# A change to a kernel

A Trainium2 kernel in Tile. Each change is traced through the code before it is run; then its result is given, and at the end why.

## The inputs

From the reference program:

~~~python
kernel_name = 'mk_conv_attn_hybrid_d2_conv_nhwc96_b0d37e'
~~~

The reference program's inputs, by name, type and shape:

~~~text
x: float32 [4, 64, 64, 96]
L0_conv_ln_gamma: float32 [96]
L0_conv_ln_beta: float32 [96]
L0_conv_W_in: float32 [96, 4896]
L0_conv_b_in: float32 [4896]
L0_conv_W_out: float32 [96, 96]
L0_conv_b_out: float32 [96]
L1_attn_Wqkv: float32 [96, 288]
L1_attn_bqkv: float32 [288]
L1_attn_Wff: float32 [96, 96]
L1_attn_bff: float32 [96]
L1_ffn_W1: float32 [384, 96]
L1_ffn_b1: float32 [384]
L1_ffn_W2: float32 [96, 384]
L1_ffn_b2: float32 [96]
~~~

## The kernel

This version passes the check below.

~~~python
from contextlib import ExitStack
import concourse.bass as bass
import concourse.tile as tile
from concourse import mybir
from concourse.masks import make_identity
from concourse._compat import with_exitstack
F32 = mybir.dt.float32
F32R = mybir.dt.float32r
F16 = mybir.dt.float16
F8 = mybir.dt.float8e5
AF = mybir.ActivationFunctionType
ALU = mybir.AluOpType
AX = mybir.AxisListType
P = 128
B, H, W, C = 4, 64, 64, 96
L = H * W
S = 16
CA = C + 1
J = 4
TC = P * J
NCH = L // TC
N = B * NCH
NCG = C // 32
NSH = S // 4
NT = NCG * NSH
G = 32
GR = C // G
HEADS = 6
D = C // HEADS
HID = 4 * C
NK = HID // P
A0, B0, C0 = 3 * C, 3 * C + C * S, 3 * C + 2 * C * S
FRONT = -22
GN0, GN_EVERY = 22, 6
FFN0 = 15
XBUFS = 2 * NCH + 5
DRAIN_EVERY = 2
@with_exitstack
def conv_attn_hybrid_kernel(
    ctx: ExitStack,
    tc: tile.TileContext,
    x: bass.AP,
    ln_gamma: bass.AP,
    ln_beta: bass.AP,
    w_in: bass.AP,
    b_in: bass.AP,
    w_out: bass.AP,
    b_out: bass.AP,
    wqkv: bass.AP,
    bqkv: bass.AP,
    wff: bass.AP,
    bff: bass.AP,
    w1: bass.AP,
    b1: bass.AP,
    w2: bass.AP,
    b2: bass.AP,
    out: bass.AP,
):
    nc = tc.nc
    PSUM = bass.MemoryType.PSUM
    ctx.enter_context(tc.manual_schedule())
    const = ctx.enter_context(tc.tile_pool(name="const", bufs=1))
    big = ctx.enter_context(tc.tile_pool(name="big", bufs=2))
    work = ctx.enter_context(tc.tile_pool(name="work", bufs=2))
    small = ctx.enter_context(tc.tile_pool(name="small", bufs=4))
    psum = ctx.enter_context(tc.tile_pool(name="psum", bufs=1, space=PSUM))
    BANKS = {"A": 2, "B": 1, "C": 1, "Y": 1, "M": 2, "G": 1}
    def bank(tag, shape, name):
        return psum.tile(shape, F32, tag=tag, name=name, bufs=BANKS[tag])
    x_v = x.rearrange("b h w c -> b (h w c)").rearrange(
        "b (i j p c) -> b i p j c", i=NCH, p=P, j=J
    )
    out_v = out.rearrange("b h w c -> b (h w c)").rearrange(
        "b (i j p c) -> b i p j c", i=NCH, p=P, j=J
    )
    xt = {}
    def load_x(b, i):
        t = big.tile([P, J, C], F32, tag="x", name=f"x_{b}_{i}", bufs=XBUFS)
        nc.sync.dma_start(t, x_v[b, i])
        xt[b, i] = t
    for i in range(NCH):
        load_x(0, i)
    gam = const.tile([C, 1], F32, name="gam")
    nc.scalar.dma_start(gam, ln_gamma.unsqueeze(1))
    bet = const.tile([C, 1], F32, name="bet")
    nc.scalar.dma_start(bet, ln_beta.unsqueeze(1))
    raw0 = big.tile([C, A0], F32, tag="x", name="raw0", bufs=XBUFS)
    nc.scalar.dma_start(raw0, w_in[:, 0:A0])
    raws, brows = {}, {}
    for k, c0 in enumerate((B0, A0, C0)):
        for cg in range(NCG):
            t = big.tile([C, 32 * S], F32, tag="xat", name=f"raw{k}{cg}", bufs=NCH + 2)
            n0 = c0 + cg * 32 * S
            nc.scalar.dma_start(t, w_in[:, n0 : n0 + 32 * S])
            raws[k, cg] = t
        brows[k] = work.tile([NCG, 32 * S], F32, tag="ch", name=f"brow{k}", bufs=6)
        nc.scalar.dma_start(
            brows[k], b_in[c0 : c0 + C * S].rearrange("(g n) -> g n", g=NCG)
        )
    b_dug = const.tile([C, 3], F32, name="b_dug")
    for k in range(3):
        nc.scalar.dma_start(b_dug[:, k : k + 1], b_in[k * C : (k + 1) * C].unsqueeze(1))
    ident = const.tile([P, P], F32, name="ident")
    make_identity(nc, ident)
    ones = const.tile([P, P], F32, name="ones")
    nc.gpsimd.memset(ones, 1.0)
    def blocks(name, heads, width, value):
        t = const.tile([C, heads, width], F32, name=name)
        nc.gpsimd.memset(t, value)
        nc.gpsimd.affine_select(
            out=t, in_=t, compare_op=ALU.is_ge, fill=0.0, base=0,
            pattern=[[-width, heads], [0, width]], channel_multiplier=1,
        )
        nc.gpsimd.affine_select(
            out=t, in_=t, compare_op=ALU.is_ge, fill=0.0, base=width - 1,
            pattern=[[width, heads], [0, width]], channel_multiplier=-1,
        )
        return t.rearrange("p h d -> p (h d)")
    third = blocks("third", G, GR, 1.0 / GR)
    mhalf = const.tile([P, J], F32, name="mhalf")
    nc.gpsimd.memset(mhalf, -0.5)
    def split_high(dst, src):
        nc.scalar.copy(dst[0:C, 0], src)
    def split_low(dst, src, engine):
        engine.tensor_tensor(dst[0:C, 1], src, dst[0:C, 0].bitcast(F32), ALU.subtract)
    def split_copies(dst):
        v = dst.bitcast(F32)
        nc.sync.dma_start(v[C:P, 0], v[64:C, 0])
        nc.sync.dma_start(v[C:P, 1], v[64:C, 1])
        nc.sync.dma_start(v[0:64, 2], v[0:64, 0])
        nc.sync.dma_start(v[64:P, 2], v[0:64, 1])
    def split_rows(xs, xl, lo):
        nc.sync.dma_start(xl[0:64, :].bitcast(F32), lo[0:64, :].bitcast(F32))
        nc.sync.dma_start(xl[64:P, :].bitcast(F32), lo[0:64, :].bitcast(F32))
        nc.sync.dma_start(xs[C:P, :].bitcast(F32), lo[64:C, :].bitcast(F32))
    def project(ps, wt, split):
        xs, xl = split
        for n, mv in enumerate((xs, xs, xl)):
            nc.tensor.matmul(ps, lhsT=wt[:, n], rhs=mv, start=(n == 0), stop=(n == 2))
    bets = const.tile([P, 2], F32R, name="bets")
    betl = const.tile([P, 2], F32R, name="betl")
    betlo = const.tile([C, 2], F32R, name="betlo")
    nc.scalar.copy(bets[0:C, :], bet.to_broadcast([C, 2]))
    nc.gpsimd.tensor_tensor(
        betlo, bet.to_broadcast([C, 2]), bets[0:C, :].bitcast(F32), ALU.subtract
    )
    split_rows(bets, betl, betlo)
    w_dug = const.tile([P, 3, 3 * C], F32R, name="w_dug")
    split_high(w_dug, raw0)
    split_low(w_dug, raw0, nc.gpsimd)
    split_copies(w_dug)
    w_bac = [const.tile([P, 3, NCG, NSH * P], F32R, name=f"w_{k}") for k in range(3)]
    b_bac = const.tile([P, 3, NCG, NSH], F32, name="b_bac")
    def cols(k, cg):
        return (
            w_bac[k][:, :, cg].rearrange("k n (s c) -> k n s c", s=S),
            raws[k, cg].rearrange("k (c s) -> k s c", s=S),
        )
    def high(k):
        for cg in range(NCG):
            split_high(*cols(k, cg))
    def low(k, engine):
        for cg in range(NCG):
            split_low(*cols(k, cg), engine)
        split_copies(w_bac[k].rearrange("k n g c -> k n (g c)"))
    def bias_dug():
        ps = bank("Y", [C, 3, 2], "dug_ps")
        for k in range(3):
            project(ps[:, k], w_dug[:, :, k * C : (k + 1) * C], (bets, betl))
        nc.vector.tensor_tensor(b_dug, b_dug, ps[:, :, 0], ALU.add)
    betd = []
    for nm, t in (("s", bets), ("l", betl)):
        m = const.tile([P, NCG, 4], F32R, name=f"betd_{nm}")
        nc.gpsimd.memset(m.bitcast(F32), 0.0)
        for cg in range(NCG):
            nc.gpsimd.tensor_copy(m[:, cg, cg : cg + 1], t[:, 0:1].bitcast(F32))
        betd.append(m)
    def bias(k):
        ps = bank("Y", [4, NSH * P], f"bias_ps{k}")
        for cg in range(NCG):
            for n, t in enumerate((betd[0], betd[0], betd[1])):
                nc.tensor.matmul(
                    ps, lhsT=t[:, cg, :], rhs=w_bac[k][:, n, cg],
                    start=(cg == 0 and n == 0), stop=(cg == NCG - 1 and n == 2),
                )
        row = work.tile([NCG, NSH * P], F32, tag="ch", name=f"bias{k}", bufs=6)
        nc.vector.tensor_tensor(
            row.rearrange("g (s c) -> g s c", s=S),
            ps[0:NCG].rearrange("g (s c) -> g s c", s=S),
            brows[k].rearrange("g (c s) -> g s c", s=S), ALU.add,
        )
        t_ps = bank("C", [P, NSH, NCG], f"biast_ps{k}")
        for sh in range(NSH):
            nc.tensor.transpose(
                t_ps[:, sh, :], row[:, sh * P : (sh + 1) * P], ident[:NCG, :NCG]
            )
        nc.vector.tensor_copy(b_bac[:, k], t_ps.rearrange("p h g -> p g h"))
    w_o = const.tile([CA, C], F32, name="w_o")
    nc.scalar.dma_start(w_o[0:C, :], w_out)
    nc.scalar.dma_start(w_o[C:CA, :], b_out.unsqueeze(0))
    w_qkv = const.tile([CA, 3 * C], F32, name="w_qkv")
    nc.scalar.dma_start(w_qkv[0:C, :], wqkv)
    nc.scalar.dma_start(w_qkv[C:CA, :], bqkv.unsqueeze(0))
    w_ff = const.tile([C, C], F32, name="w_ff")
    nc.scalar.dma_start(w_ff, wff)
    w_qt = const.tile([CA, CA], F32, name="w_qt")
    kvff = const.tile([CA, C], F32, name="kvff")
    nc.scalar.dma_start(kvff[C:CA, :], bff.unsqueeze(0))
    w1_q = const.tile([C, HID], F8, name="w1_q")
    w2_q = const.tile([P, NK, C], F8, name="w2_q")
    b1_q = const.tile([P, NK], F32, name="b1_q")
    b2_q = const.tile([P, C], F32, name="b2_q")
    w1_sb = big.tile([P, NK, C], F32, tag="x", name="w1_sb", bufs=XBUFS)
    nc.scalar.dma_start(w1_sb, w1.rearrange("(m p) k -> p m k", p=P))
    w2_sb = big.tile([C, HID], F32, tag="x", name="w2_sb", bufs=XBUFS)
    nc.scalar.dma_start(w2_sb, w2)
    b1_sb = big.tile([NK, P], F32, tag="x", name="b1_sb", bufs=XBUFS)
    nc.scalar.dma_start(b1_sb, b1.rearrange("(m p) -> m p", p=P))
    b2_sb = big.tile([P, C], F32, tag="x", name="b2_sb", bufs=XBUFS)
    nc.scalar.dma_start(b2_sb, b2.partition_broadcast(P))
    def weights_attention():
        nc.gpsimd.memset(w_qt[C:CA, :], 0.0)
        nc.gpsimd.memset(w_qt[C:CA, C:CA], 1.0)
        ps = bank("Y", [C, CA], "wq_ps")
        nc.tensor.transpose(ps, w_qkv[:, 0:C], ident[:CA, :CA])
        nc.vector.tensor_copy(w_qt[0:C, :], ps)
    def weights_ffn1():
        ps = bank("Y", [C, HID], "w1_ps")
        for m in range(NK):
            nc.tensor.transpose(ps[:, m * P : (m + 1) * P], w1_sb[:, m, :], ident)
        nc.vector.tensor_copy(w1_q, ps, saturate=False)
    def weights_ffn2():
        ps = bank("Y", [P, NK, C], "w2_ps")
        for m in range(NK):
            nc.tensor.transpose(ps[:, m, :], w2_sb[:, m * P : (m + 1) * P], ident[:C, :C])
        nc.vector.tensor_copy(w2_q, ps, saturate=False)
    def weights_bias():
        ps = bank("Y", [P, NK], "b1_ps")
        nc.tensor.transpose(ps, b1_sb, ident[:NK, :NK])
        b1_8 = small.tile([P, NK], F8, tag="b1_8", name="b1_8", bufs=1)
        nc.vector.tensor_copy(b1_8, ps, saturate=False)
        nc.vector.tensor_copy(b1_q, b1_8)
        b2_8 = small.tile([P, C], F8, tag="b2_8", name="b2_8", bufs=1)
        nc.vector.tensor_copy(b2_8, b2_sb, saturate=False)
        nc.vector.tensor_copy(b2_q, b2_8)
    yg = const.tile([CA, TC], F32, name="yg")
    nc.gpsimd.memset(yg[C:CA, :], 1.0)
    xa_t = []
    for r in range(2):
        t = const.tile([P, J, CA], F32, tag=f"xa{r}", name=f"xa{r}")
        nc.gpsimd.memset(t[:, :, C:CA], 1.0)
        xa_t.append(t)
    fold = const.tile([P, 32], F32, name="fold")
    hmask = []
    def late_constants():
        nc.gpsimd.tensor_tensor(fold, ident[:, 0:32], ident[:, 32:64], ALU.add)
        nc.gpsimd.tensor_tensor(fold, fold, ident[:, 64:96], ALU.add)
        nc.gpsimd.tensor_tensor(fold, fold, ident[:, 96:128], ALU.add)
        hmask.append(blocks("hmask", HEADS, D, D ** -0.5))
    gram_ps = bank("G", [CA, CA], "gram")
    nc.vector.memset(gram_ps, 0.0)
    def rsqrt(dst, var, eps):
        nc.gpsimd.tensor_scalar(dst, var, eps, None, ALU.add)
        nc.gpsimd.tensor_tensor(dst, dst, mhalf[:, : dst.shape[1]], ALU.pow)
    class LayerNorm:
        def __init__(self, eps, nm):
            self.eps, self.nm = eps, nm
        def stats(self, src):
            st = small.tile([P, J, 6], F32, tag="st", name=f"st_{self.nm}")
            self.mv = small.tile([P, J, 2], F32, tag="mv", name=f"mv_{self.nm}")
            for j in range(J):
                nc.vector.bn_stats(st[:, j, :], src[:, j, :])
            for j in range(J):
                nc.vector.bn_aggr(self.mv[:, j, :], st[:, j, :])
        def rstd(self):
            self.r = small.tile([P, J], F32, tag="rstd", name=f"rstd_{self.nm}")
            rsqrt(self.r, self.mv[:, :, 1], self.eps)
        def apply(self, dst, src):
            nmr = small.tile([P, J], F32, tag="nmr", name=f"nmr_{self.nm}")
            nc.vector.scalar_tensor_tensor(
                nmr, self.mv[:, :, 0], -1.0, self.r, ALU.mult, ALU.mult
            )
            for j in range(J):
                nc.scalar.activation(
                    dst[:, j, 0:C], src[:, j, :], AF.Identity,
                    bias=nmr[:, j : j + 1], scale=self.r[:, j : j + 1],
                )
        def apply_vector(self, dst, src):
            for j in range(J):
                nc.vector.tensor_scalar(
                    dst[:, j, 0:C], src[:, j, :], self.mv[:, j, 0:1], self.r[:, j : j + 1],
                    ALU.subtract, ALU.mult,
                )
    gn = {}
    def flat(t):
        return t.rearrange("p j c -> p (j c)")
    steps = {}
    def at(step, fn, *args):
        steps.setdefault(step, []).append((fn, args))
    class GroupNorm:
        def __init__(self, b):
            self.b = b
            self.mv = small.tile([C, 2], F32, tag="gmv", name=f"gmv_{b}", bufs=2)
        def transpose(self, n, tag):
            self.ps = bank(tag, [C, TC], f"gx_ps_{self.b}_{n}")
            for j in range(J):
                nc.tensor.transpose(
                    self.ps[:, j * P : (j + 1) * P], xt[self.b, n][:, j, :], ident
                )
        def stats(self, n):
            if n == 0:
                self.st = small.tile([C, NCH, 6], F32, tag="gst", name="gst_0", bufs=1)
            nc.vector.bn_stats(self.st[:, n, :], self.ps)
        def aggregate(self):
            nc.vector.bn_aggr(self.mv, self.st)
        def first(self):
            self.transpose(0, "B")
            t = small.tile([C, 1], F32, tag="gc", name=f"gc_{self.b}", bufs=2)
            nc.scalar.activation(self.ps, self.ps, AF.Copy, accum_out=t)
            self.c = small.tile([C, 1], F32, tag="gmc", name=f"gmc_{self.b}", bufs=2)
            nc.scalar.activation(self.c, t, AF.Copy, scale=-1.0 / TC)
            self.s = small.tile([C, 2, NCH], F32, tag="gsq", name=f"gsq_{self.b}", bufs=2)
        def sums(self, n):
            self.transpose(n, "B")
            for k, fn in enumerate((AF.Identity, AF.Square)):
                nc.scalar.activation(
                    self.ps, self.ps, fn, bias=self.c if k == 0 else 0.0,
                    accum_out=self.s[:, k, n : n + 1],
                )
        def moments(self):
            t = small.tile([C, 2], F32, tag="gt", name=f"gt_{self.b}", bufs=2)
            nc.vector.tensor_reduce(t, self.s, AX.X, ALU.add)
            nc.vector.tensor_scalar_mul(t, t, 1.0 / L)
            nc.vector.tensor_tensor(self.mv[:, 0:1], t[:, 0:1], self.c, ALU.subtract)
            nc.vector.tensor_tensor(t[:, 0:1], t[:, 0:1], t[:, 0:1], ALU.mult)
            nc.vector.tensor_tensor(self.mv[:, 1:2], t[:, 1:2], t[:, 0:1], ALU.subtract)
        def mean(self):
            ps = bank("M", [C, 2], f"gm_ps_{self.b}")
            nc.tensor.matmul(ps[:, 0:1], lhsT=third, rhs=self.mv[:, 0:1], start=True, stop=True)
            self.m = small.tile([C, 2], F32, tag="gm", name=f"gm_{self.b}", bufs=2)
            nc.vector.tensor_copy(self.m[:, 0:1], ps[:, 0:1])
            w = small.tile([C, 1], F32, tag="gw", name=f"gw_{self.b}", bufs=2)
            nc.vector.tensor_tensor(w, self.mv[:, 0:1], self.m[:, 0:1], ALU.subtract)
            nc.vector.scalar_tensor_tensor(
                w, w, w, self.mv[:, 1:2], ALU.mult, ALU.add
            )
            self.w = w
        def root(self):
            ps = bank("M", [C, 2], f"gv_ps_{self.b}")
            nc.tensor.matmul(ps[:, 0:1], lhsT=third, rhs=self.w, start=True, stop=True)
            v = small.tile([C, 1], F32, tag="gv", name=f"gv_{self.b}", bufs=2)
            nc.vector.tensor_scalar(v, ps[:, 0:1], 1e-5, None, ALU.add)
            nc.gpsimd.tensor_tensor(self.m[:, 1:2], v, mhalf[0:C, 0:1], ALU.pow)
        def diagonal(self):
            self.dg = small.tile([C, 2, C], F32, tag="gdg", name=f"gdg_{self.b}", bufs=1)
            for k in range(2):
                nc.scalar.activation(
                    self.dg[:, k, :], ident[0:C, 0:C], AF.Copy, scale=self.m[:, k : k + 1]
                )
        def spread(self):
            ps = bank("M", [P, 2, C], f"gmr_ps_{self.b}")
            nc.tensor.matmul(
                ps.rearrange("p k c -> p (k c)"), lhsT=ones[0:C, :],
                rhs=self.dg.rearrange("p k c -> p (k c)"), start=True, stop=True,
            )
            t = small.tile([P, 2, C], F32, tag="gmr", name=f"gmr_{self.b}", bufs=2)
            nc.scalar.copy(t, ps)
            gn[self.b] = [t[:, k, :].unsqueeze(1).to_broadcast([P, J, C]) for k in range(2)]
    def gn_first():
        q = GroupNorm(0)
        for n in range(NCH):
            q.transpose(n, "AM"[n % 2])
            q.stats(n)
        q.aggregate()
        q.mean()
        q.root()
        q.diagonal()
        q.spread()
    def group_norm(b, s0):
        q = {}
        def make():
            q["g"] = GroupNorm(b)
            q["g"].first()
        def call(name, *args):
            getattr(q["g"], name)(*args)
        at(s0 + GN0 - 6, make)
        for n in range(NCH):
            at(s0 + GN0 + GN_EVERY * n - 8, load_x, b, n)
            at(s0 + GN0 + GN_EVERY * n, call, "sums", n)
        e = s0 + GN0 + GN_EVERY * (NCH - 1) + 1
        for n, name in enumerate(("moments", "mean", "root", "diagonal", "spread")):
            at(e + n, call, name)
    split, rep, gate = {}, {}, {}
    def front(b, i, s0):
        nm = f"{b}_{i}"
        v, ln = {}, LayerNorm(1e-3, f"c_{nm}")
        def centre():
            v["t"] = big.tile([P, J, C], F32, tag="z", name=f"z_{nm}")
            nc.gpsimd.tensor_tensor(v["t"], xt[b, i], gn[b][0], ALU.subtract)
        def scale():
            nc.gpsimd.tensor_tensor(v["t"], v["t"], gn[b][1], ALU.mult)
        def transpose():
            v["ps"] = bank("M", [C, TC], f"xnt_ps_{nm}")
            for j in range(J):
                nc.tensor.transpose(v["ps"][:, j * P : (j + 1) * P], v["t"][:, j, :], ident)
        def high():
            v["xs"] = work.tile([P, TC], F32R, tag="xs", name=f"xs_{nm}")
            nc.scalar.activation(v["xs"][0:C, :], v["ps"], AF.Copy, scale=gam)
        def low():
            lo = work.tile([C, TC], F32R, tag="lo", name=f"lo_{nm}", bufs=1)
            v["xl"] = work.tile([P, TC], F32R, tag="xl", name=f"xl_{nm}")
            nc.vector.scalar_tensor_tensor(
                lo, v["ps"], gam, v["xs"][0:C, :].bitcast(F32), ALU.mult, ALU.subtract
            )
            split_rows(v["xs"], v["xl"], lo)
            split[b, i] = v["xs"], v["xl"]
        def copies(tag, src):
            for cg in range(NCG):
                t = work.tile([P, TC], F32, tag=tag, name=f"{tag}_{nm}_{cg}", bufs=5)
                for q in range(4):
                    nc.sync.dma_start(t[q * 32 : (q + 1) * 32, :], src[cg * 32 : (cg + 1) * 32, :])
                rep[tag, b, i, cg] = t
        def proj(k):
            ps = v["ps"] = bank("M", [C, TC], f"dug{k}_ps_{nm}")
            project(ps, w_dug[:, :, k * C : (k + 1) * C], split[b, i])
        def d_out():
            v["d"] = work.tile([C, TC], F32, tag="d", name=f"d_{nm}", bufs=1)
            nc.scalar.activation(v["d"], v["ps"], AF.Identity, bias=b_dug[:, 2:3])
            copies("d4", v["d"])
        def du_out():
            du = work.tile([C, TC], F32, tag="du", name=f"du_{nm}", bufs=1)
            nc.vector.scalar_tensor_tensor(
                du, v["ps"], b_dug[:, 0:1], v["d"], ALU.add, ALU.mult
            )
            copies("du4", du)
        def gate_out():
            gate[b, i] = work.tile([C, TC], F32, tag="gate", name=f"gate_{nm}")
            nc.scalar.activation(gate[b, i], v["ps"], AF.Sigmoid, bias=b_dug[:, 1:2])
        s = s0 + FRONT
        at(s, centre)
        at(s + 1, scale)
        at(s + 5, lambda: ln.stats(v["t"]))
        at(s + 6, ln.rstd)
        at(s + 7, lambda: ln.apply(v["t"], v["t"]))
        at(s + 10, transpose)
        at(s + 11, high)
        at(s + 11, low)
        at(s + 14, proj, 2)
        at(s + 15, d_out)
        at(s + 15, proj, 0)
        at(s + 16, du_out)
        at(s + 16, proj, 1)
        at(s + 17, gate_out)
    state = {}
    class Tile:
        def __init__(self, k):
            self.g, r = divmod(k, NT)
            self.sh, self.cg = divmod(r, NCG)
            self.b, self.i = divmod(self.g, NCH)
            self.nm = f"{self.b}_{self.i}_{self.sh}_{self.cg}"
            self.cols = slice(self.sh * P, (self.sh + 1) * P)
        def proj(self, tag, wt):
            ps = bank(tag, [P, TC], f"{tag}ps_{self.nm}")
            project(ps, wt[:, :, self.cg, self.cols], split[self.b, self.i])
            return ps
        def bias(self, k):
            return b_bac[:, k, self.cg, self.sh : self.sh + 1]
        def b_proj(self):
            self.b_ps = self.proj("B", w_bac[0])
        def b_copy(self):
            self.bu = work.tile([P, TC], F32, tag="bu", name=f"bu_{self.nm}", bufs=4)
            nc.scalar.activation(self.bu, self.b_ps, AF.Identity, bias=self.bias(0))
        def b_mul(self):
            nc.gpsimd.tensor_tensor(
                self.bu, self.bu, rep["du4", self.b, self.i, self.cg], ALU.mult
            )
        def a_proj(self):
            self.a_ps = self.proj("A", w_bac[1])
        def a_mul(self):
            nc.vector.scalar_tensor_tensor(
                self.a_ps, self.a_ps, self.bias(1), rep["d4", self.b, self.i, self.cg],
                ALU.add, ALU.mult,
            )
        def scan(self):
            self.h = work.tile([P, TC], F32, tag="h", name=f"h_{self.nm}", bufs=3)
            nc.vector.tensor_tensor_scan(
                self.h, self.a_ps, self.bu,
                0.0 if self.i == 0 else state[self.sh, self.cg], ALU.mult, ALU.add,
            )
        def keep(self):
            if self.i < NCH - 1:
                st = small.tile(
                    [P, 1], F32, tag=f"state{self.sh}{self.cg}", name=f"state_{self.nm}", bufs=2
                )
                nc.scalar.copy(st, self.h[:, TC - 1 : TC])
                state[self.sh, self.cg] = st
        def c_proj(self):
            self.c_ps = self.proj("C", w_bac[2])
        def c_mul(self):
            self.ch = work.tile([P, TC], F32, tag="ch", name=f"ch_{self.nm}", bufs=6)
            nc.vector.scalar_tensor_tensor(
                self.ch, self.c_ps, self.bias(2), self.h, ALU.add, ALU.mult
            )
    tiles = {}
    y_ps = {}
    def state_sum(b, i, sh):
        g = b * NCH + i
        if sh == 0:
            y_ps[g] = bank("Y", [C, TC], f"y_ps_{b}_{i}")
        for cg in range(NCG):
            nc.tensor.matmul(
                y_ps[g][cg * 32 : (cg + 1) * 32, :], lhsT=fold,
                rhs=tiles.pop(g * NT + NCG * sh + cg).ch,
                start=(sh == 0), stop=(sh == NSH - 1),
                tile_position=(0, 32 * cg), skip_group_check=True,
            )
    xat = {}
    def tail(b, i, s0):
        nm = f"{b}_{i}"
        v, ln = {}, LayerNorm(1e-5, f"a_{nm}")
        t, xa = xt[b, i], xa_t[i % 2]
        def gated():
            nc.vector.tensor_tensor(
                yg[0:C, :], y_ps.pop(b * NCH + i), gate.pop((b, i)), ALU.mult
            )
        def project_out():
            ps = v["ps"] = bank("M", [P, J, C], f"o_ps_{nm}")
            for j in range(J):
                nc.tensor.matmul(
                    ps[:, j, :], lhsT=yg[:, j * P : (j + 1) * P], rhs=w_o, start=True, stop=True
                )
        def residual():
            nc.vector.tensor_tensor(t, v["ps"], t, ALU.add)
        def gram():
            ps = v["ps"] = bank("M", [CA, J, P], f"xat_ps_{nm}")
            for j in range(J):
                nc.tensor.transpose(ps[:, j, :], xa[:, j, :], ident)
            for j in range(J):
                nc.tensor.matmul(
                    gram_ps, lhsT=xa[:, j, :], rhs=xa[:, j, :], start=False,
                    stop=(i == NCH - 1 and j == J - 1), skip_group_check=True,
                )
        def keep():
            xat[b, i] = big.tile([CA, J, P], F32, tag="xat", name=f"xat_{nm}", bufs=NCH + 2)
            nc.scalar.copy(xat[b, i], v["ps"])
        at(s0 + 1, gated)
        at(s0 + 2, project_out)
        at(s0 + 3, residual)
        at(s0 + 4, lambda: ln.stats(t))
        at(s0 + 5, ln.rstd)
        at(s0 + 6, lambda: ln.apply(xa, t))
        at(s0 + 7, gram)
        at(s0 + 8, keep)
    rmat = {}
    def attn_matrix(b, s0):
        v = {}
        def gram_out():
            v["g"] = work.tile([CA, CA], F32, tag="g_sb", name=f"g_sb_{b}", bufs=1)
            nc.vector.tensor_copy(v["g"], gram_ps)
            nc.vector.memset(gram_ps, 0.0)
        def mm(shape, nm, lhsT, rhs):
            v["ps"] = bank("M", shape, f"{nm}_ps_{b}")
            nc.tensor.matmul(v["ps"], lhsT=lhsT, rhs=rhs, start=True, stop=True)
        def gk():
            mm([CA, C], "gk", v["g"], w_qkv[:, C : 2 * C])
            v["gk"] = work.tile([CA, C], F32, tag="gk", name=f"gk_{b}", bufs=1)
            nc.vector.tensor_copy(v["gk"], v["ps"])
        def kv():
            mm([C, C], "kv", w_qkv[:, 2 * C : 3 * C], v["gk"])
            v["kv"] = work.tile([C, C], F32, tag="kv", name=f"kv_{b}", bufs=1)
            nc.vector.tensor_tensor(
                v["kv"], v["ps"], hmask[0], ALU.mult
            )
        def ff():
            mm([C, C], "f", v["kv"], w_ff)
            nc.vector.tensor_copy(kvff[0:C, :], v["ps"])
        def r():
            mm([CA, C], "r", w_qt, kvff)
            rmat[b] = work.tile([CA, C], F32, tag="rmat", name=f"rmat_{b}")
            nc.vector.tensor_copy(rmat[b], v["ps"])
        for n, fn in enumerate((gram_out, gk, kv, ff, r)):
            at(s0 + 8 + n, fn)
    def ffn(b, i, s0, drain):
        nm = f"{b}_{i}"
        v, ln = {}, LayerNorm(1e-5, f"f_{nm}")
        t = xt[b, i]
        def attention():
            ps = v["ps"] = bank("A" if drain else "M", [P, J, C], f"a_ps_{nm}")
            xa = xat.pop((b, i))
            for j in range(J):
                nc.tensor.matmul(
                    ps[:, j, :], lhsT=xa[:, j, :], rhs=rmat[b], start=True, stop=True
                )
        def residual():
            nc.vector.tensor_tensor(t, v["ps"], t, ALU.add)
        def apply():
            v["xn"] = work.tile([P, J, C], F32, tag="xn2", name=f"xn2_{nm}", bufs=1)
            (ln.apply_vector if drain else ln.apply)(v["xn"], t)
        def transpose():
            ps = bank("B" if drain else "M", [C, TC], f"xq_ps_{nm}")
            for j in range(J):
                nc.tensor.transpose(ps[:, j * P : (j + 1) * P], v["xn"][:, j, :], ident)
            v["xq"] = work.tile([C, TC], F8, tag="xq", name=f"xq_{nm}")
            nc.scalar.activation(v["xq"], ps, AF.Copy, saturate=False)
        def hidden(m):
            v["h", m] = bank(("C", "Y", "M")[m] if drain else "M", [P, TC], f"h_ps{m}_{nm}")
            nc.tensor.matmul(
                v["h", m], lhsT=w1_q[:, m * P : (m + 1) * P], rhs=v["xq"], start=True, stop=True
            )
        def relu(m):
            if m == 0:
                v["hq"] = work.tile([P, NK, TC], F8, tag="hq", name=f"hq_{nm}", bufs=1)
            h16 = work.tile([P, TC], F16, tag="h16", name=f"h16_{m}_{nm}")
            nc.scalar.copy(h16, v["h", m])
            hr = work.tile([P, TC], F16, tag="hr", name=f"hr_{m}_{nm}")
            bias = b1_q[:, m : m + 1]
            if drain:
                nc.vector.tensor_scalar(hr, h16, bias, 0.0, ALU.add, ALU.max)
            else:
                nc.scalar.activation(hr, h16, AF.Relu, bias=bias)
            v["hr", m] = hr
        def quant(m):
            nc.scalar.activation(v["hq"][:, m, :], v["hr", m], AF.Copy, saturate=False)
        def project_out():
            ps = v["ps"] = bank("M", [P, J, C], f"y2_ps_{nm}")
            for j in range(J):
                for m in range(NK):
                    nc.tensor.matmul(
                        ps[:, j, :], lhsT=v["hq"][:, m, j * P : (j + 1) * P], rhs=w2_q[:, m, :],
                        start=(m == 0), stop=(m == NK - 1),
                    )
        def round_out():
            v["y16"] = work.tile([P, J, C], F16, tag="y16", name=f"y16_{nm}", bufs=1)
            nc.scalar.copy(v["y16"], v["ps"])
        def bias_out():
            v["yb"] = work.tile([P, J, C], F16, tag="yb", name=f"yb_{nm}", bufs=1)
            nc.gpsimd.tensor_tensor(
                v["yb"], v["y16"], b2_q.unsqueeze(1).to_broadcast([P, J, C]), ALU.add
            )
        def store():
            o = work.tile([P, J, C], F32, tag="o", name=f"o_{nm}", bufs=1)
            nc.gpsimd.tensor_tensor(o, t, v["yb"], ALU.add)
            nc.sync.dma_start(out_v[b, i], o)
        at(s0, attention)
        at(s0 + 1, residual)
        at(s0 + 2, lambda: ln.stats(t))
        at(s0 + 3, ln.rstd)
        at(s0 + 4, apply)
        at(s0 + 5, transpose)
        for m in range(NK):
            at(s0 + 6 + m, hidden, m)
            at(s0 + 7 + m, relu, m)
            at(s0 + 7 + m + drain, quant, m)
        at(s0 + 10 + drain, project_out)
        at(s0 + 11 + drain, round_out)
        at(s0 + 12 + drain, bias_out)
        at(s0 + 13 + drain, store)
    high(0)
    low(0, nc.gpsimd)
    gn_first()
    high(1)
    low(1, nc.vector)
    high(2)
    at(FRONT, bias_dug)
    at(FRONT + 5, bias, 0)
    at(FRONT + 6, low, 2, nc.vector)
    at(FRONT + 10, bias, 1)
    at(FRONT + 14, bias, 2)
    at(FRONT + 10, late_constants)
    for n, fn in enumerate((weights_attention, weights_ffn1, weights_ffn2, weights_bias)):
        at(FRONT + 15 + n, fn)
    K = N * NT
    for b in range(B):
        for i in range(NCH):
            s0 = (b * NCH + i) * NT
            front(b, i, s0)
            for sh in range(NSH):
                at(s0 + NCG * (sh + 1), state_sum, b, i, sh)
            at(s0 + NT, tail, b, i, s0 + NT)
            if b < B - 1:
                at(s0 + NCH * NT + FFN0, ffn, b, i, s0 + NCH * NT + FFN0, False)
            else:
                e = K + FFN0 + DRAIN_EVERY * i
                at(e, ffn, b, i, e, True)
        if b + 1 < B:
            group_norm(b + 1, b * NCH * NT)
        at((b + 1) * NCH * NT, attn_matrix, b, (b + 1) * NCH * NT)
    def call(step):
        todo = steps.get(step, [])
        n = 0
        while n < len(todo):
            fn, args = todo[n]
            fn(*args)
            n += 1
    s = FRONT
    while s < K or any(q >= s for q in steps):
        for k in (s, s + 1, s + 2):
            if 0 <= k < K and k not in tiles:
                tiles[k] = Tile(k)
        if 0 <= s + 1 < K:
            tiles[s + 1].a_proj()
        if 0 <= s < K:
            tiles[s].c_proj()
        if 0 < s <= K:
            last.keep()
        if 0 <= s + 1 < K:
            tiles[s + 1].b_mul()
        if 0 <= s < K:
            last = tiles[s]
            last.scan()
        if 0 <= s + 1 < K:
            tiles[s + 1].a_mul()
        if 0 <= s < K:
            last.c_mul()
        call(s)
        if 0 <= s + 2 < K:
            tiles[s + 2].b_proj()
            tiles[s + 2].b_copy()
        s += 1
_INS = [
    "x", "L0_conv_ln_gamma", "L0_conv_ln_beta", "L0_conv_W_in", "L0_conv_b_in", "L0_conv_W_out",
    "L0_conv_b_out", "L1_attn_Wqkv", "L1_attn_bqkv", "L1_attn_Wff", "L1_attn_bff", "L1_ffn_W1",
    "L1_ffn_b1", "L1_ffn_W2", "L1_ffn_b2",
]
_OUTS = [((B, H, W, C), "float32")]
def kernel(**inputs):
    import numpy as _np
    import concourse.bacc as _bacc
    import concourse.tile as _tile
    from concourse import mybir as _mybir
    from concourse.bass_utils import run_bass_kernel_spmd as _run
    nc = _bacc.Bacc("TRN2", target_bir_lowering=False, num_devices=1)
    arrays, args = {}, []
    for name in _INS:
        a = _np.ascontiguousarray(inputs[name])
        arrays[f"in_{name}_dram"] = a
        args.append(nc.dram_tensor(f"in_{name}_dram", a.shape, _mybir.dt.from_np(a.dtype), kind="ExternalInput").ap())
    for i, (shape, dtype) in enumerate(_OUTS):
        dt = _mybir.dt.from_np(_np.dtype(dtype))
        args.append(nc.dram_tensor(f"out_{i}_dram", shape, dt, kind="ExternalOutput").ap())
    with _tile.TileContext(nc) as tc:
        conv_attn_hybrid_kernel(tc, *args)
    r = _run(nc, [arrays], core_ids=[0])
    got = tuple(r.results[0][f"out_{i}_dram"] for i in range(len(_OUTS)))
    return got[0]
~~~

## The check

Each version is built for the chip and then run in the instruction-level simulator with its race detector on. The run must end, and the outputs must be finite and agree with the reference within bounds. A version can fail by a data race, a semaphore race, a deadlock, NaN or inf, wrong values, a read of memory that it has not written, or a refusal by the build. The simulator fills memory that was never written with NaN and refuses most reads of bytes that still belong to an earlier tile. Tile gives a tile its slot at its first write; tiles of one tag take their slots in the order in which the code first writes them, while other ready work may be reordered; a deadlock over slots is found when the kernel is built. The race detector takes semaphore waits and drains, with what follows from them, as order. Queue order serves between TensorE's matmuls and transposes, except in the row-tile case below; on another engine it does not order a compute instruction's write after an earlier compute instruction's read, whatever the distance. It also counts as data races, when nothing orders them, two engines on one PSUM bank and 32-partition quadrant, reads included; two matmuls from different row tiles of one tiling mode into one bank and quadrant; and two Pool instructions in which different Q7 cores both read or both write the same 16 partitions, the cores being counted from each operand's start partition. A wait on an engine's compute instruction covers its earlier compute instructions. Most reads of SBUF or PSUM bytes last written under another tensor's name are refused, padding included.

## Change 1, to the kernel above

~~~diff
--- before.py
+++ after.py
@@ -31,9 +31,9 @@
 NK = HID // P
 A0, B0, C0 = 3 * C, 3 * C + C * S, 3 * C + 2 * C * S
 FRONT = -22
-GN0, GN_EVERY = 22, 6
-FFN0 = 15
-XBUFS = 2 * NCH + 5
+GN0, GN_EVERY = 24, 6
+FFN0 = 26
+XBUFS = 2 * NCH + 6
 DRAIN_EVERY = 2
 @with_exitstack
 def conv_attn_hybrid_kernel(
@@ -93,7 +93,7 @@
             n0 = c0 + cg * 32 * S
             nc.scalar.dma_start(t, w_in[:, n0 : n0 + 32 * S])
             raws[k, cg] = t
-        brows[k] = work.tile([NCG, 32 * S], F32, tag="ch", name=f"brow{k}", bufs=6)
+        brows[k] = work.tile([NCG, 32 * S], F32, tag="ch", name=f"brow{k}", bufs=8)
         nc.scalar.dma_start(
             brows[k], b_in[c0 : c0 + C * S].rearrange("(g n) -> g n", g=NCG)
         )
@@ -183,7 +183,7 @@
                     ps, lhsT=t[:, cg, :], rhs=w_bac[k][:, n, cg],
                     start=(cg == 0 and n == 0), stop=(cg == NCG - 1 and n == 2),
                 )
-        row = work.tile([NCG, NSH * P], F32, tag="ch", name=f"bias{k}", bufs=6)
+        row = work.tile([NCG, NSH * P], F32, tag="ch", name=f"bias{k}", bufs=8)
         nc.vector.tensor_tensor(
             row.rearrange("g (s c) -> g s c", s=S),
             ps[0:NCG].rearrange("g (s c) -> g s c", s=S),
@@ -352,7 +352,7 @@
             nc.vector.tensor_scalar(v, ps[:, 0:1], 1e-5, None, ALU.add)
             nc.gpsimd.tensor_tensor(self.m[:, 1:2], v, mhalf[0:C, 0:1], ALU.pow)
         def diagonal(self):
-            self.dg = small.tile([C, 2, C], F32, tag="gdg", name=f"gdg_{self.b}", bufs=1)
+            self.dg = work.tile([C, 2, C], F32, tag="o", name=f"gdg_{self.b}", bufs=1)
             for k in range(2):
                 nc.scalar.activation(
                     self.dg[:, k, :], ident[0:C, 0:C], AF.Copy, scale=self.m[:, k : k + 1]
@@ -383,9 +383,9 @@
             q["g"].first()
         def call(name, *args):
             getattr(q["g"], name)(*args)
-        at(s0 + GN0 - 6, make)
+        at(s0 + GN0 - 1, make)
         for n in range(NCH):
-            at(s0 + GN0 + GN_EVERY * n - 8, load_x, b, n)
+            at(s0 + GN0 + GN_EVERY * n - 3, load_x, b, n)
             at(s0 + GN0 + GN_EVERY * n, call, "sums", n)
         e = s0 + GN0 + GN_EVERY * (NCH - 1) + 1
         for n, name in enumerate(("moments", "mean", "root", "diagonal", "spread")):
@@ -468,7 +468,7 @@
         def b_proj(self):
             self.b_ps = self.proj("B", w_bac[0])
         def b_copy(self):
-            self.bu = work.tile([P, TC], F32, tag="bu", name=f"bu_{self.nm}", bufs=4)
+            self.bu = work.tile([P, TC], F32, tag="bu", name=f"bu_{self.nm}", bufs=5)
             nc.scalar.activation(self.bu, self.b_ps, AF.Identity, bias=self.bias(0))
         def b_mul(self):
             nc.gpsimd.tensor_tensor(
@@ -482,7 +482,7 @@
                 ALU.add, ALU.mult,
             )
         def scan(self):
-            self.h = work.tile([P, TC], F32, tag="h", name=f"h_{self.nm}", bufs=3)
+            self.h = work.tile([P, TC], F32, tag="h", name=f"h_{self.nm}", bufs=2)
             nc.vector.tensor_tensor_scan(
                 self.h, self.a_ps, self.bu,
                 0.0 if self.i == 0 else state[self.sh, self.cg], ALU.mult, ALU.add,
@@ -497,12 +497,16 @@
         def c_proj(self):
             self.c_ps = self.proj("C", w_bac[2])
         def c_mul(self):
-            self.ch = work.tile([P, TC], F32, tag="ch", name=f"ch_{self.nm}", bufs=6)
+            self.ch = work.tile([P, TC], F32, tag="ch", name=f"ch_{self.nm}", bufs=8)
             nc.vector.scalar_tensor_tensor(
                 self.ch, self.c_ps, self.bias(2), self.h, ALU.add, ALU.mult
             )
     tiles = {}
     y_ps = {}
+    def pair_sum(k):
+        t = tiles.pop(k).ch
+        s = tiles[k - NCG].ch
+        nc.gpsimd.tensor_tensor(s, s, t, ALU.add)
     def state_sum(b, i, sh):
         g = b * NCH + i
         if sh == 0:
@@ -511,7 +515,7 @@
             nc.tensor.matmul(
                 y_ps[g][cg * 32 : (cg + 1) * 32, :], lhsT=fold,
                 rhs=tiles.pop(g * NT + NCG * sh + cg).ch,
-                start=(sh == 0), stop=(sh == NSH - 1),
+                start=(sh == 0), stop=(sh == NSH - 2),
                 tile_position=(0, 32 * cg), skip_group_check=True,
             )
     xat = {}
@@ -549,8 +553,8 @@
         at(s0 + 4, lambda: ln.stats(t))
         at(s0 + 5, ln.rstd)
         at(s0 + 6, lambda: ln.apply(xa, t))
-        at(s0 + 7, gram)
-        at(s0 + 8, keep)
+        at(s0 + 8, gram)
+        at(s0 + 9, keep)
     rmat = {}
     def attn_matrix(b, s0):
         v = {}
@@ -579,7 +583,7 @@
             rmat[b] = work.tile([CA, C], F32, tag="rmat", name=f"rmat_{b}")
             nc.vector.tensor_copy(rmat[b], v["ps"])
         for n, fn in enumerate((gram_out, gk, kv, ff, r)):
-            at(s0 + 8 + n, fn)
+            at(s0 + 10 + n, fn)
     def ffn(b, i, s0, drain):
         nm = f"{b}_{i}"
         v, ln = {}, LayerNorm(1e-5, f"f_{nm}")
@@ -610,9 +614,9 @@
         def relu(m):
             if m == 0:
                 v["hq"] = work.tile([P, NK, TC], F8, tag="hq", name=f"hq_{nm}", bufs=1)
-            h16 = work.tile([P, TC], F16, tag="h16", name=f"h16_{m}_{nm}")
+            h16 = work.tile([P, TC], F16, tag="h16", name=f"h16_{m}_{nm}", bufs=1)
             nc.scalar.copy(h16, v["h", m])
-            hr = work.tile([P, TC], F16, tag="hr", name=f"hr_{m}_{nm}")
+            hr = work.tile([P, TC], F16, tag="hr", name=f"hr_{m}_{nm}", bufs=1)
             bias = b1_q[:, m : m + 1]
             if drain:
                 nc.vector.tensor_scalar(hr, h16, bias, 0.0, ALU.add, ALU.max)
@@ -646,15 +650,15 @@
         at(s0 + 2, lambda: ln.stats(t))
         at(s0 + 3, ln.rstd)
         at(s0 + 4, apply)
-        at(s0 + 5, transpose)
-        for m in range(NK):
-            at(s0 + 6 + m, hidden, m)
-            at(s0 + 7 + m, relu, m)
-            at(s0 + 7 + m + drain, quant, m)
-        at(s0 + 10 + drain, project_out)
-        at(s0 + 11 + drain, round_out)
-        at(s0 + 12 + drain, bias_out)
-        at(s0 + 13 + drain, store)
+        at(s0 + 6, transpose)
+        for m, d in enumerate((8, 9, 11)):
+            at(s0 + d, hidden, m)
+            at(s0 + d + 1, relu, m)
+            at(s0 + d + 1, quant, m)
+        at(s0 + (14 if drain else 17), project_out)
+        at(s0 + (15 if drain else 18), round_out)
+        at(s0 + (16 if drain else 19), bias_out)
+        at(s0 + (17 if drain else 20), store)
     high(0)
     low(0, nc.gpsimd)
     gn_first()
@@ -674,13 +678,15 @@
         for i in range(NCH):
             s0 = (b * NCH + i) * NT
             front(b, i, s0)
-            for sh in range(NSH):
-                at(s0 + NCG * (sh + 1), state_sum, b, i, sh)
-            at(s0 + NT, tail, b, i, s0 + NT)
+            for sh in range(0, NSH, 2):
+                for cg in range(NCG):
+                    at(s0 + NCG * (sh + 1) + cg + 1, pair_sum, s0 + NCG * (sh + 1) + cg)
+                at(s0 + NCG * (sh + 2) + 1, state_sum, b, i, sh)
+            at(s0 + NT, tail, b, i, s0 + NT + 1)
             if b < B - 1:
                 at(s0 + NCH * NT + FFN0, ffn, b, i, s0 + NCH * NT + FFN0, False)
             else:
-                e = K + FFN0 + DRAIN_EVERY * i
+                e = K + 16 + DRAIN_EVERY * i
                 at(e, ffn, b, i, e, True)
         if b + 1 < B:
             group_norm(b + 1, b * NCH * NT)
@@ -693,9 +699,11 @@
             fn(*args)
             n += 1
     s = FRONT
+    made = set()
     while s < K or any(q >= s for q in steps):
-        for k in (s, s + 1, s + 2):
-            if 0 <= k < K and k not in tiles:
+        for k in (s, s + 1, s + 2, s + 3):
+            if 0 <= k < K and k not in made:
+                made.add(k)
                 tiles[k] = Tile(k)
         if 0 <= s + 1 < K:
             tiles[s + 1].a_proj()
@@ -703,8 +711,8 @@
             tiles[s].c_proj()
         if 0 < s <= K:
             last.keep()
-        if 0 <= s + 1 < K:
-            tiles[s + 1].b_mul()
+        if 0 <= s + 2 < K:
+            tiles[s + 2].b_mul()
         if 0 <= s < K:
             last = tiles[s]
             last.scan()
@@ -713,9 +721,9 @@
         if 0 <= s < K:
             last.c_mul()
         call(s)
-        if 0 <= s + 2 < K:
-            tiles[s + 2].b_proj()
-            tiles[s + 2].b_copy()
+        if 0 <= s + 3 < K:
+            tiles[s + 3].b_proj()
+            tiles[s + 3].b_copy()
         s += 1
 _INS = [
     "x", "L0_conv_ln_gamma", "L0_conv_ln_beta", "L0_conv_W_in", "L0_conv_b_in", "L0_conv_W_out",
~~~

### Trace

1. The diff, hunk by hunk.
- `GN0` 24, `FFN0` 26, `XBUFS` 22: the step table and tag "x".
- Tag "ch" goes from 6 to 8 bufs (brow, bias, c_mul).
- `self.dg` moves from `small` "gdg" to `work` "o", one slot.
- `make` moves to GN0-1 and `load_x` to GN0+6n-3.
- "bu" gets 5 bufs, "h" gets 2.
- `pair_sum` is added on Pool; `state_sum` runs for sh 0 and 2 only, with stop at NSH-2.
- gram moves to +8, keep to +9, and `attn_matrix` to +10+n.
- "h16" and "hr" get 1 buf each.
- The ffn step offsets change; hidden runs at 8, 9, 11.
- tail is shifted by one; the drain start is `K + 16 + DRAIN_EVERY * i`.
- The main loop gains a `made` set; b_mul runs for s+2, and b_proj and b_copy for s+3.

2. Constants: NCH = 8, NT = 12, K = 384, NK = 3.
Is there space? Bytes per partition, padded to 32:
- big: x 22·1536 = 33792, z 3072, xat 20480; together 57344.
- work: ch 16384, xs/lo/xl 10240, d4 and du4 20480, d/du/gate 8192, bu 10240, h 4096, g_sb/gk/kv/rmat 1952, xn2 1536, xq 1024, hq 1536, h16 and hr 2048, y16 and yb 1536, o 1536; together 80800.
- const: w_bac 55296 plus the rest 14880; together 70176.
- small: about 3968.

The total is 212288. The Trainium skill's SBUF page gives about 208 KiB usable on trn2, that is about 212,800. It fits by about 500 bytes, so no refusal is visible here.

3. "x" slots: does `load_x` ever find none free? Batch 2 loads at 117+6n; batch 0 stores at 122+12i+20 = 142+12i. Before step 117, 16 tiles are live. The count reaches 21 at 141, drops to 20 at 142, and is 22 at 153, 21 at 154 and 22 at 159. For batch 3 it starts at 18 before step 213 and peaks at 22 at steps 249 and 255. The 22 slots cover the peak exactly. Reads follow loads: `make` at s0+23 comes after the load at s0+21.

4. `pair_sum` and "ch". Tile k = 3 is written by `c_mul` at step 3 and popped at step 4, with `s = tiles[k - NCG].ch` being tile 0. `state_sum` at step 7 reads tiles 0, 1, 2. The second half pairs at steps 10, 11, 12 and sums at 13. At step 7 ch 0 to 7 have been written, which is eight slots; ch 8 comes at step 8, after the release. The last stop is sh = 2 = NSH-2. All operands are fp32 SBUF tiles, legal for Pool, and Tile orders the in-place add. `gated` runs at s0+14, after 13. The arithmetic is still the sum over sh.

5. b pipeline: `b_proj` and `b_copy` of tile s+3, `b_mul` of s+2, scan of s. Live "bu" tiles are at most s to s+3, within 5. The first trip has s = -3 making tile 0, with its `b_mul` at s = -2; du4 of group 0 is written at FRONT+16 = -6, before it. "h" with 2 bufs: `keep` reads tile s-1 before scan s, and c_mul s-1 has also read it; this closes.

6. Gram and matrix: the last gram of batch 0 is at 84+13+8 = 105 and `gram_out` at 106; the next batch's first gram is at 117. r is at 110 and the first attention at 122. For batch 3, r is at 398 and attention at 400. "xat" holds at most nine of ten tiles.

7. "o" shared by `dg` and `o`: at step 166, diagonal of GroupNorm(2) is listed first (registered at setup) and `store` of ffn(0,2) second. The Pool store then waits for the spread matmul of step 167. Could that matmul need something behind the store? It needs `dg` from ScalarE and an M bank freed by ScalarE's `keep` at 166; c_proj ahead of it needs scans whose `b_mul` was issued two steps before. No path returns to the store, so this wait ends.

8. Steady-state ffn spacing is 12 steps. quant runs at offsets 9, 10, 12 and `project_out` at 17; the next ffn's quant 0 is at 21. One "hq", one "h16" and one "hr" suffice there.

9. The drain: spacing is `DRAIN_EVERY = 2`. For ffn i starting at e, `for m, d in enumerate((8, 9, 11))` with `at(s0 + d + 1, relu, m)` and `quant` gives m = 0 at e+9, m = 1 at e+10, m = 2 at e+12, and `project_out` at e+14. For i+1 the relu/quant steps are e+11, e+12, e+14. With i = 0, e = 400: ffn 0 at 409, 410, 412, project_out at 414; ffn 1 quant 0 at 411.
Question: can ffn 1's quant 0 run at 411? It makes the first write to hq of ffn 1, under `tag="hq", ... bufs=1`. That slot belongs to ffn 0's hq until `project_out` of ffn 0 has read all three `v["hq"][:, m, ...]`. That matmul needs quant 2 of ffn 0, listed at 412. On ScalarE in code order quant 2 stands behind quant 0 of ffn 1, which is waiting for it.

10. Could reordering let quant 2 of ffn 0 pass? It reads hr of (ffn 0, m = 2), first written at 412. Tag "hr" now has one slot and its tiles are first written in code order: hr (ffn 1, m = 0) at 411 comes before hr (ffn 0, m = 2) at 412. The slot of hr (ffn 1, 0) is released only by quant 0 of ffn 1, its only reader. The circle is: quant 0 of ffn 1 waits for the hq slot, so for project_out of ffn 0, so for quant 2 of ffn 0, so for hr (ffn 0, 2), so for the hr slot, so for quant 0 of ffn 1. No reordering breaks it.

11. Cross-check with the version before: drain quants at offsets 8, 9, 10 and project_out at 11; the next quant 0 fell at 10 too, but was listed after the earlier ffn's quant 2. All three quants of i preceded it, so no circle existed. Spreading the offsets to 8, 9, 11 moves m = 2 past the successor's m = 0.

12. Weighing: space, x slots, pairing and the shared "o" hold. The slot circle over "hq" and "hr" arises for the first two drain ffns on every schedule, and it is met when the kernel is built. The forecast is a deadlock over slots.

Verdict before the run: it deadlocks (chance of passing: 4 in 100).

### Result

The version deadlocked.

~~~text
DeadlockException: Deadlock detected!
Tile hq_3_0_15279 (needed by I-15284, InstActivation from kernel.py::627) is waiting for a slot of tag 'hq' of pool 'work' (bufs=1); all of that tag's slots are held by hq_2_7_15231.
Tile h_ps1_3_1_15338 (needed by I-15339, InstMatmult from kernel.py::611) is waiting for a slot of tag 'Y' of pool 'psum' (bufs=1); all of that tag's slots are held by h_ps1_3_0_15285.
If the tiles on a line above must be live at the same time, raise bufs= for their tag or give some of them another tag.
  line 749, in kernel: with _tile.TileContext(nc) as tc:
~~~

## Trying a fix

The message names an earlier pair than steps 9 and 10. hq_3_0 waits for the only slot, held by hq_2_7. ffn(2,7) starts at 276+96+26 = 398: quants 407, 408, 410, project_out 415. ffn(3,0) starts at K+16 = 400: quant 0 at 409, before quant 2 and project_out of ffn(2,7). The second line follows: h_ps1_3_1 (411) needs Y, held by h_ps1_3_0, whose relu(1) copy (410) stands behind that quant 0 on ScalarE. FFN0 26 and the offsets 11 and 17 set this off. The drain repeats the slip, as (8, 9, 11) with DRAIN_EVERY 2 puts a successor's quant at 11 before quant 2 at 12. A repair must list each project_out before the next quant 0, at both places. A second hq slot costs 1536 bytes where about 500 remain.

~~~diff
--- before.py
+++ after.py
@@ -652,12 +652,12 @@
         at(s0 + 4, apply)
         at(s0 + 6, transpose)
-        for m, d in enumerate((8, 9, 11)):
+        for m, d in enumerate((8, 9, 10 if drain else 11)):
             at(s0 + d, hidden, m)
             at(s0 + d + 1, relu, m)
             at(s0 + d + 1, quant, m)
-        at(s0 + (14 if drain else 17), project_out)
-        at(s0 + (15 if drain else 18), round_out)
-        at(s0 + (16 if drain else 19), bias_out)
-        at(s0 + (17 if drain else 20), store)
+        at(s0 + (11 if drain else 17), project_out)
+        at(s0 + (12 if drain else 18), round_out)
+        at(s0 + (13 if drain else 19), bias_out)
+        at(s0 + (14 if drain else 20), store)
     high(0)
     low(0, nc.gpsimd)
@@ -687,5 +687,5 @@
                 at(s0 + NCH * NT + FFN0, ffn, b, i, s0 + NCH * NT + FFN0, False)
             else:
-                e = K + 16 + DRAIN_EVERY * i
+                e = K + 22 + DRAIN_EVERY * i
                 at(e, ffn, b, i, e, True)
         if b + 1 < B:
~~~

ffn(3,0) starts at 406, so its quant 0 is at 415, listed after project_out of ffn(2,7). In the drain, quant 2 and project_out at offset 11 are registered before the successor's quant 0 in that step. The h16, hr, xn2, xq, y16, yb, o, C, Y and M slots are also released earlier in the code. Space is unchanged. The remaining risk is a race in the simulated run that the deadlock hid. Chance of passing: 84 in 100.

The patched version passed the check.

The run confirms that the build now ends and the check passes; the patched version was not run on a chip. It cures the fault for both pairs, though no run tested a hunk alone. "A repair must list each project_out before the next quant 0" is too strong: the kernel before the change lists it one step after. The drain gives up its start at 400 and its wider offsets. By the listed steps, `DRAIN_EVERY` 6 with start `K + 23`, and the offsets as the change set them, would also clear both places: quant 0 of (3,0) at 416 after 415, and each next quant 0 at offset 15 after project_out at 14. That version was not run.

## Why change 1 failed

The rule, from the message and the stated Tile behaviour: a tile takes its slot at its first write, so with `bufs=1` under `tc.manual_schedule()` nothing that the earlier user's last read needs may stand behind the later user's first write on its engine. Before the change the starts 387 and 399 kept the seam clear: `project_out` of (2,7) at 397, first drain quant at 407. Inside the drain, each quant 2 was listed before the next quant 0.

On a chip. The build stops while the instructions are being ordered, so no program exists and nothing reaches a chip.

The trace in hindsight. Right mechanism, wrong first pair. Step 9 decided it: quant 0 of the later FFN is issued before quant 2 of the earlier one while "hq" has one slot.

Step 12 names the wrong pair for the circle that the build meets, in "arises for the first two drain ffns": the collision of (2,7) and (3,0) comes first. Step 8's 12-step spacing holds only within the steady state; the gap of 2 across the seam was not tried. The (3,0)/(3,1) circle of steps 9 and 10 follows from the code but was not run as such; the patched version removes it too.

The space sum recounts to 212288 bytes, and the "x" peak to 22. The wait on the shared "o" of step 7 did end: h_ps1_3_0 already holds its slot, its inputs come through dg of batch 3, and that tile takes the one "o" slot after the store of (0,2).

To carry over. When stage offsets or start steps change for a tag with one slot, lay out absolute steps across the seam between two schedules, and check that nothing which the earlier user's last read needs stands behind the later user's first write on its engine. The last read itself may be listed later if it is on another engine, as in the kernel before the change, where project_out of one drain FFN is at offset 11 on TensorE and quant 0 of the next at offset 10 on ScalarE.
